# Transformer layer with convolved query-key projections, attention and a quantised linear map

A Trainium2 kernel in raw Bass, and a series of changes to it. Each change is traced through the code, then its result is given.

The first block walks eight chunks of 512 positions, building the query, key, value, tau and delta data and storing the split parts to DRAM, while early score units are already computed. A score unit is two matmuls into a pair of PSUM banks, which the vector engine reduces to row maxima in `mx`; `s_full` and `s_free` pass the banks back and forth. The pool engine folds the maxima, negates them and splits them into `nm_pad`, and they are stored as two extra rows of `q_set`. The second block runs 32 attention steps: `st` computes the transposed scores with those rows, the scalar engine applies `Exp`, and `pv_half` multiplies by the values. Score units for later steps run between these matmuls, and explicit semaphores order all engines and DMAs.

## The inputs

The reference program's inputs, by name, type and shape:

~~~text
L0_attn_x: float32 [2, 2048, 256]
L0_attn_Wq_w: float32 [256, 256]
L0_attn_Wq_b: float32 [256]
L0_attn_Wk_w: float32 [256, 256]
L0_attn_Wk_b: float32 [256]
L0_attn_Wv_w: float32 [256, 256]
L0_attn_Wv_b: float32 [256]
L0_attn_convq_w: float32 [256, 256, 3]
L0_attn_convq_b: float32 [256]
L0_attn_convk_w: float32 [256, 256, 3]
L0_attn_convk_b: float32 [256]
L0_attn_qproj_w: float32 [256, 512]
L0_attn_qproj_b: float32 [256]
L0_attn_kproj_w: float32 [256, 512]
L0_attn_kproj_b: float32 [256]
L0_attn_tau1_w: float32 [512, 1, 3]
L0_attn_tau1_b: float32 [512]
L0_attn_tau2_w: float32 [16, 512, 1]
L0_attn_tau2_b: float32 [16]
L0_attn_del1_w: float32 [512, 1, 3]
L0_attn_del1_b: float32 [512]
L0_attn_del2_w: float32 [16, 512, 1]
L0_attn_del2_b: float32 [16]
L0_attn_out_w: float32 [256, 256]
L0_attn_out_b: float32 [256]
L0_ffn_weight: float32 [256, 256]
L0_ffn_bias: float32 [256]
L0_ffn_delta_w: float32 [256, 8]
L0_ffn_delta_act: float32 [1]
~~~

## The kernel

This version passes the check below. Parts that the changes do not touch are left out, as marked.

~~~python
from contextlib import ExitStack
import concourse.bass as bass
from concourse import mybir
F32 = mybir.dt.float32
I32 = mybir.dt.int32
F32R = mybir.dt.float32r
BF16 = mybir.dt.bfloat16
ALU = mybir.AluOpType
ACT = mybir.ActivationFunctionType
AX = mybir.AxisListType
P = 128
NB, L, D = 2, 2048, 256
H, DK = 16, 16
CT = D // P
TAPS = 3
LP = L + TAPS - 1
CH = 512
NQ = L // CH
NCHUNK = NB * NQ
TT = CH // P
HG = 4
NG = NB * H // HG
NIT = NG * NQ
KT = L // P
HALF = P // 2
HH = HG // 2
K_PARTS = (0, 0, 1)
Q_PARTS = (0, 1, 0)
TERMS = len(K_PARTS)
ROW_AUG = TERMS * DK
ROW_MAX = ROW_AUG + 2
K_S = ROW_MAX
K_ST = ROW_MAX + 2
VW = DK + 1
ZW = 64
BLOCK = 32
NBLK = D // BLOCK
EPS = 1e-5
TINY = 1e-30
LN2 = 0.6931471805599453
ROOT_START = float(0x5F3759DF)
NEWTON = 3
EXPONENT = 0x7F800000
THREE = ((0, 0), (0, 1), (1, 0))
GROUP_DMAS = 2 * (TERMS + HH * TERMS + 1)
def chain(eng, sem, base=0):
    count = [0]
    def link(instruction):
        count[0] += 1
        instruction.then_inc(sem, 1)
        eng.wait_ge(sem, base + count[0])
    link.count = count
    return link
def high(eng, part, x):
    return eng.tensor_copy(part, x)
def low(eng, part, x, high_part):
    return eng.tensor_tensor(part, x, high_part.bitcast(F32), ALU.subtract)
# ... lines 58 to 76 left out
def layer_kernel(nc, t, out):
    dram = lambda name, shape, dt: nc.dram_tensor(name, shape, dt, kind="Internal").ap()
    k_parts = dram("k_parts", [2, NB, H, DK, L], F32)
    q_parts = dram("q_parts", [2, NB, H, DK, L], F32)
    delta_parts = dram("delta_parts", [2, NB, H, L], F32)
    tau_rows = dram("tau_rows", [NB, H, L], F32)
    att = dram("att", [NIT, P, CH], F32)
    max_rows = dram("max_rows", [NIT, BLOCK, P], F32)
    z_rows = dram("z_rows", [NCHUNK, HG, HG, CH], F32)
    rz_rows = dram("rz_rows", [NCHUNK, HG, HG, CH], F32)
    with ExitStack() as top:
        def sb(ctx, name, shape, dt=F32):
            return ctx.enter_context(nc.sbuf_tensor(name, shape, dt))
        def sem(name):
            return top.enter_context(nc.semaphore(name))
        ps = top.enter_context(nc.psum_tensor("ps", [P, 8, CH], F32))
# ... lines 93 to 101 left out
        dve_chain = sem("dve_chain")
        def group_load(eng, g, done, cols=slice(0, L)):
            b, h0 = g // (H // HG), g % (H // HG) * HG
            whole = [c for c in range(NQ) if cols.start <= c * CH < cols.stop]
            chunks = slice(whole[0], whole[-1] + 1)
            for half in range(2):
                base = HALF * half
                heads = slice(h0 + HH * half, h0 + HH * (half + 1))
                for r in range(TERMS):
                    rows = slice(base + DK * r, base + DK * (r + 1))
                    eng.dma_start(k_set[rows, g % 2, :, cols].bitcast(F32),
                                  k_parts[K_PARTS[r], b, heads, :, cols].rearrange("h d l -> d h l")).then_inc(done, 16)
                    for jh in range(HH):
                        eng.dma_start(q_set[rows, g % 2, chunks, jh, :].bitcast(F32),
                                      q_parts[Q_PARTS[r], b, heads.start + jh, :, cols].rearrange("d (c l) -> d c l", l=CH)).then_inc(done, 16)
                eng.dma_start(k_set[base + ROW_AUG:base + ROW_AUG + 2, g % 2, :, cols].bitcast(F32),
                              delta_parts[:, b, heads, cols]).then_inc(done, 16)
        loads_of = lambda groups: 16 * GROUP_DMAS * (NQ + groups - 1)
        UNITS = HH * TT * NQ
        LEAD = 24
        W_AT, FT_AT = (22, 0), (25, UNITS // 2)
        O_AT = {(28 + n, 8 * a + 5): ("o", n, a) for n in range(3) for a in range(TT)}
        items = []
        for j in range(NIT):
            for u in range(UNITS):
                items.append((j, u))
                if (j, u) == FT_AT:
                    items.append((j, "ft"))
                if (j, u) in O_AT:
                    items.append((j, O_AT[j, u]))
        FOLD_AHEAD = LEAD // 4
        FOLD_ORDER = [(qt, jh) for qt in range(TT) for jh in range(HH)]
        o_at = {u[1:]: s for s, (j, u) in enumerate(items) if (j, u) in [(k[0], v) for k, v in O_AT.items()]}
        SLOTS = 2 * KT
        s_bank = lambda s: 4 + 2 * (s % 2)
        warm_exp = sb(top, "warm_exp", [P, 1])
        mn = sb(top, "mn", [P, HG * TT])
        nm = sb(top, "nm", [P, HG * TT])
        nm_pad = sb(top, "nm_pad", [P, BLOCK], F32R)
        nm_parts = nm_pad[:].rearrange("p (a t r) -> p a t r", a=2, t=2)
        mx_folded, nm_max, nm_high, rows_out, rows_set = sem("mx_folded"), sem("nm_max"), sem("nm_high"), sem("rows_out"), sem("rows_set")
        ROWS_INC = 16 * 2
        mx = sb(top, "mx", [P, 2, 2, HH, TT, NQ])
        s_full, s_free = sem("s_full"), sem("s_free")
        nm_ready, group_loaded = sem("nm_ready"), sem("group_loaded")
        def rows_of(half, count):
            return slice(HALF * half, HALF * half + count)
        def place_of(j, u):
            if j == 0:
                return u % (HH * TT) // HH, u % HH, u // (HH * TT)
            return u // (HH * NQ), u // NQ % HH, u % NQ
        def s_unit(pe, s):
            j, u = items[s]
            if s >= 2:
                pe.wait_ge(s_free, s - 1)
            g = j // NQ
            qt, jh, kc = place_of(j, u)
            if j == 0 and (qt, jh) == (0, 0):
                pe.wait_ge(group_loaded, 16 * GROUP_DMAS * (kc + 1))
            if u == 0 and j % NQ == 0 and j > 0:
                pe.wait_ge(group_loaded, loads_of(g + 1))
            for half in range(2):
                r = rows_of(half, K_S)
                last = nc.tensor.matmul(ps[:, s_bank(s) + half, :], q_set[r, g % 2, j % NQ, jh, qt * P:(qt + 1) * P],
                                        k_set[r, g % 2, jh, kc * CH:(kc + 1) * CH], start=True, stop=True)
            last.then_inc(s_full, 1)
        def max_unit(dve, s):
            j, u = items[s]
            dve.wait_ge(s_full, s + 1)
            qt, jh, kc = place_of(j, u)
            b0 = s_bank(s)
            nc.vector.tensor_reduce(mx[:, j % 2, :, jh, qt, kc], ps[:, b0:b0 + 2, :], AX.X, ALU.max).then_inc(s_free, 1)
        unit_at = {(j,) + place_of(j, u): s for s, (j, u) in enumerate(items) if isinstance(u, int)}
        def fold(pool, j, n):
            qt, jh = FOLD_ORDER[n]
            done = 2 * (len(FOLD_ORDER) * j + n + 1)
            pool.wait_ge(s_free, unit_at[j, qt, jh, NQ - 1] + 1)
            rows = [((half * HH + jh) * TT + qt, mx[:, j % 2, half, jh, qt]) for half in range(2)]
            for r, parts in rows:
                nc.gpsimd.tensor_scalar(mn[:, r:r + 1], parts[:, 0:1], parts[:, 1:2], parts[:, 2:3], ALU.max, ALU.max).then_inc(mx_folded, 1)
            pool.wait_ge(mx_folded, done)
            for r, parts in rows:
                nc.gpsimd.tensor_scalar(nm[:, r:r + 1], mn[:, r:r + 1], parts[:, 3:4], -1.0, ALU.max, ALU.mult).then_inc(nm_max, 1)
        def split_max(pool, j):
            pool.wait_ge(nm_max, 2 * len(FOLD_ORDER) * (j + 1))
            if j > 0:
                pool.wait_ge(rows_out, 16 * j)
            cols = nm[:].rearrange("p (a r) -> p a r", a=2)
            high(nc.gpsimd, nm_parts[:, :, 0], cols).then_inc(nm_high, 1)
            pool.wait_ge(nm_high, j + 1)
            low(nc.gpsimd, nm_parts[:, :, 1], cols, nm_parts[:, :, 0]).then_inc(nm_ready, 1)
        def rows_store(sp, j):
            sp.wait_ge(nm_ready, j + 1)
            g = j // NQ
            sp.dma_start(max_rows[j].rearrange("r p -> p r"), nm_pad[:].bitcast(F32), allow_slow_non_contiguous=True).then_inc(rows_out, 16)
            sp.wait_ge(rows_out, 16 * (j + 1))
            for half in range(2):
                row = HALF * half + ROW_MAX
                sp.dma_start(q_set[row:row + 2, g % 2, j % NQ].bitcast(F32),
                             max_rows[j, BLOCK // 2 * half:BLOCK // 2 * (half + 1)].rearrange("(t j q) p -> t j (q p)", t=2, j=HH)).then_inc(rows_set, 16)
        early = top.enter_context(ExitStack())
        q_sp = sb(early, "q_sp", [P, CT, 2, CH], F32R)
        k_sp = sb(early, "k_sp", [P, CT, 2, CH], F32R)
        td = sb(early, "td", [48, CH])
        d_sp = sb(early, "d_sp", [48, 2, CH], F32R)
        x_c = sb(early, "x_c", [P, 2, CT, CH + TAPS - 1])
# ... lines 208 to 224 left out
        W_CONV, W_PROJ = 2 * CT * TAPS * D, 2 * 2 * CT * D
# ... lines 226 to 244 left out
        k_stored, q_stored = sem("k_stored"), sem("q_stored")
        d_stored, tau_stored, tau_loaded = sem("d_stored"), sem("tau_stored"), sem("tau_loaded")
        N_DW = 8
        v_bank = lambda n, v: 5 if (n, v) == (0, 1) else 2
        TD_BANK = 3
        COMBOS = [(k, c, r) for c in range(CT) for r in range(2) for k in range(2)]
        PAIR_AT = lambda *places: [2 * int(p in places) for p in range(15)]
        PRE_STEP = {2: PAIR_AT(10, 14)} | {n: PAIR_AT(6, 10, 14) for n in range(3, 7)} | {7: PAIR_AT(0, 2, 4, 6, 8, 10, 12)}
        DVE_PLACES = ((0, 1, 2), (3, 4, 5), (6,), (7, 8, 9), (10,), (11, 12, 13), (14,))
        pre_at, PRE = {}, 0
        for n, counts in PRE_STEP.items():
            for place, count in enumerate(counts):
                pre_at[n, place] = range(PRE, PRE + count)
                PRE += count
        def edges(n):
            q = n % NQ
            cols = [(0, slice(1 if q == 0 else 0, CH - 1 if q == NQ - 1 else CH))]
            if q == 0:
                cols.append((1, slice(0, 1)))
            if q == NQ - 1:
                cols.append((2, slice(CH - 1, CH)))
            return cols
# ... lines 267 to 269 left out
        with nc.Block() as block:
            @block.sync
            def _(sp):
                def store_parts(dst, src, n, o, done):
                    b, lo = n // NQ, n % NQ * CH
                    sp.dma_start(dst[:, b, 2 * HG * o:2 * HG * (o + 1), :, lo:lo + CH].rearrange("t h d l -> (h d) t l"),
                                 src[:, o].bitcast(F32)).then_inc(done, 16)
                for s in (1, 0):
                    side = "qk"[s]
# ... lines 279 to 287 left out
                for n in range(NCHUNK):
# ... lines 289 to 296 left out
                    if n > 0:
                        sp.wait_ge(q_evac, CT * n)
                    for o in range(CT):
                        src = tau_rows[b, 2 * HG * o:2 * HG * (o + 1), lo:lo + CH].unsqueeze(1).broadcast_to([2 * HG, DK, CH])
# ... lines 301 to 319 left out
            def _(pool):
                nc.gpsimd.memset(ident_f[:], 0.0).then_inc(ident_ready, 1)
                nc.gpsimd.memset(eps_col[:], EPS).then_inc(ident_ready, 1)
                pool.wait_ge(ident_ready, 2)
                nc.gpsimd.affine_select(out=ident_f[:], in_=ident_f[:], compare_op=ALU.not_equal, fill=1.0, base=0,
                                        pattern=[[-1, P]], channel_multiplier=1).then_inc(ident_ready, 1)
                def split_low(n):
                    pool.wait_ge(x_high, n + 1)
                    low(nc.gpsimd, x_p[:, n % 2, 1], x_c[:, n % 2], x_p[:, n % 2, 0]).then_inc(x_ready, 1)
                    pool.wait_ge(x_ready, n + 1)
                for n, ones in enumerate((k_set[:].bitcast(F32), q_set[:].bitcast(F32), v_all[:, :, :, DK:VW])):
                    if n == 2:
                        split_low(0)
                        pool.wait_ge(beta_full, 2)
                    nc.gpsimd.memset(ones, 1.0).then_inc(ones_set, 1)
                    pool.wait_ge(ones_set, n + 1)
                for n in range(NCHUNK):
                    if n + 1 < NCHUNK:
                        split_low(n + 1)
                    if n == NCHUNK - 1:
                        for group in range(len(FOLD_ORDER)):
                            fold(pool, 0, group)
                        split_max(pool, 0)
                        pool.wait_ge(nm_ready, 1)
                    pool.wait_ge(d_high, n + 1)
                    low(nc.gpsimd, d_sp[32:32 + H, 1], td[32:32 + H], d_sp[32:32 + H, 0]).then_inc(d_split, 1)
                    pool.wait_ge(d_split, n + 1)
                    for o in range(CT):
                        pool.wait_ge(q_high, CT * n + o + 1)
                        low(nc.gpsimd, q_sp[:, o, 1], qx[:, o], q_sp[:, o, 0]).then_inc(q_split, 1)
                        pool.wait_ge(q_split, CT * n + o + 1)
            @block.scalar
            def _(act):
# ... lines 353 to 394 left out
                for n in range(NCHUNK):
# ... lines 396 to 399 left out
                    nc.scalar.activation(td[0:H, :], ps[0:H, TD_BANK, :], ACT.Sigmoid, bias=pw_b[0:H, :])
                    nc.scalar.activation(td[32:32 + H, :], ps[32:32 + H, TD_BANK, :], ACT.Sigmoid, bias=pw_b[32:32 + H, :]).then_inc(td_ready, 1)
                    if n + 1 < NCHUNK:
                        middle(n + 1, range(4))
# ... lines 404 to 423 left out
            def _(dve):
                def tap(n, which, js):
                    for j in js:
                        k, c, r = COMBOS[j]
                        y_ = hid[:, k, c, r]
                        dve.wait_ge(mid_ready if which == 0 else tap_done, 8 * n + j + 1)
                        nc.vector.scalar_tensor_tensor(y_, x_c[:, n % 2, c, which:which + CH], dw_w[:, k, c, r, which:which + 1], y_, ALU.mult, ALU.add
                                                       ).then_inc(tap_done if which == 0 else conv_done, 1)
# ... lines 432 to 437 left out
                def v_bias(n, v):
                    dve.wait_ge(v_full, 2 * n + v + 1)
                    if n == 0:
                        dve.wait_ge(ones_set, 3)
                    nc.vector.tensor_tensor(
                        v_all[:, n * TT + 2 * v:n * TT + 2 * v + 2, :, 0:DK], ps[:, v_bank(n, v), :].rearrange("p (a h d) -> p a h d", a=2, h=H),
                        bv_bc[:].rearrange("p (h d) -> p h d", h=H).unsqueeze(1).broadcast_to([P, 2, H, DK]), ALU.add).then_inc(v_evac, 1)
                def q_scale(n, o):
                    dve.wait_ge(q_full, CT * n + o + 1)
                    dve.wait_ge(tau_loaded, 32 * (n + 1))
                    if n > 0:
                        dve.wait_ge(q_split, CT * n)
                    for which, cols in edges(n):
                        last = nc.vector.scalar_tensor_tensor(qx[:, o, cols], ps[:, o, cols], side_bias[:, 0, o, which:which + 1],
                                                              tau_r[:, o, cols], ALU.add, ALU.mult)
                    last.then_inc(q_evac, 1)
                def m_split(s, order):
                    for t_ in range(TAPS):
# ... lines 456 to 458 left out
                        if s == 0:
                            high(nc.vector, parts[0], src).then_inc(m_out, 1)
                            dve.wait_ge(m_out, 2 * n + 1)
                            low(nc.vector, parts[1], src, parts[0]).then_inc(m_out, 1)
                        else:
                            nc.vector.tensor_scalar(parts[0], src, DK ** -0.5, None, ALU.mult).then_inc(m_out, 1)
                            dve.wait_ge(m_out, 2 * n + 1)
                            nc.vector.scalar_tensor_tensor(parts[1], src, DK ** -0.5, parts[0].bitcast(F32), ALU.mult, ALU.subtract).then_inc(m_out, 1)
                link = chain(dve, dve_chain)
                def side_bias_of(s, order):
# ... lines 469 to 501 left out
                for o in range(CT):
                    k_lows(0, o)
                def pre_max(n, place):
                    for s in (s for p in DVE_PLACES[place] for s in pre_at.get((n, p), ())):
                        j, u = items[s]
                        max_unit(dve, s)
                for n in range(NCHUNK):
                    more = n + 1 < NCHUNK
                    if more:
                        tap(n + 1, 0, range(4))
                    pre_max(n, 0)
                    if n > 0:
                        k_lows(n, 0)
# ... lines 515 to 521 left out
                        side_bias_of(0, 1)
                        v_bias(n, 0)
                    pre_max(n, 2)
                    if more:
                        tap(n + 1, 2, range(4))
                    pre_max(n, 3)
                    v_bias(n, 1)
                    pre_max(n, 4)
                    if more:
                        tap(n + 1, 2, range(4, 8))
                    q_scale(n, 0)
                    pre_max(n, 5)
                    q_scale(n, 1)
                    pre_max(n, 6)
            @block.tensor
            def _(pe):
                half = lambda n: ps[:, n // 2, (n % 2) * D:(n % 2 + 1) * D]
                for order, s in enumerate((1, 0)):
                    pe.wait_ge(w_loaded[s], 32)
                    for t_ in range(TAPS):
# ... lines 542 to 555 left out
                def beta(s, order):
                    for o in range(CT):
                        cols = slice(P * o, P * (o + 1))
                        for k in range(TAPS):
                            group = [(d_t[:, s, c, k, cols], b_in[:, s, c:c + 1]) for c in range(CT)]
                            if k == 1:
                                group += [(proj[:, s, CT + m, cols], b_conv[:, s, m:m + 1]) for m in range(CT)]
                            for n, (w, v) in enumerate(group):
                                last = nc.tensor.matmul(ps[:, 6 + order, o * 3 + k:o * 3 + k + 1], w, v, start=(n == 0), stop=(n == len(group) - 1))
                    last.then_inc(beta_full, 1)
                def project(n, side, o, done, place):
                    terms = [(c, tap, k) for c in range(CT) for tap in range(TAPS) for k in THREE]
                    for m, (c, tap, (kw, kx_)) in enumerate(terms):
                        mm = nc.tensor.matmul(ps[:, o, :], m_p[:, kw, side, c, tap, P * o:P * (o + 1)], x_p[:, n % 2, kx_, c, tap:tap + CH],
                                              start=(m == 0), stop=(m == len(terms) - 1))
                        if m == len(terms) - 1:
                            mm.then_inc(done, 1)
                        if m % 6 == 5:
                            pre_scores(n, place + m // 6)
                def values(n, v):
                    if n > 0:
                        pe.wait_ge(v_evac, 2 * n + v)
                    for a in range(2):
                        terms = [(c, k) for c in range(CT) for k in THREE]
                        lo = 1 + (2 * v + a) * P
                        for m, (c, (kx_, kw)) in enumerate(terms):
                            last = nc.tensor.matmul(ps[:, v_bank(n, v), D * a:D * (a + 1)], x_p[:, n % 2, kx_, c, lo:lo + P],
                                                    wv_p[:, kw, c, :], start=(m == 0), stop=(m == len(terms) - 1))
                    last.then_inc(v_full, 1)
                def pointwise(n):
                    if n > 0:
                        pe.wait_ge(td_ready, n)
                    for j, (k, c, r) in enumerate(COMBOS):
                        pe.wait_ge(gelu_done, 8 * n + j + 1)
                        last = nc.tensor.matmul(ps[32 * k:32 * k + H, TD_BANK, :], pw_w[:, k, 2 * c + r, :], hid[:, k, c, r, :],
                                                start=(j < 2), stop=(j >= 6))
                    last.then_inc(td_full, 1)
                def pre_scores(n, place):
                    for s in pre_at.get((n, place), ()):
                        s_unit(pe, s)
                beta(1, 0)
                pe.wait_ge(m_out, 2 * TAPS)
                for n in range(NCHUNK):
                    pe.wait_ge(x_ready, n + 1)
                    for o in range(CT):
                        if n > 0:
                            pe.wait_ge(q_evac, CT * (n - 1) + o + 1)
                        project(n, 1, o, k_full, 3 * o)
                    if n == 0:
# ... lines 605 to 609 left out
                        pe.wait_ge(dw_loaded, 16 * N_DW)
                        pointwise(0)
                    pe.wait_ge(k_split, CT * n + 1)
                    project(n, 0, 0, q_full, 7)
                    if n == 0:
                        beta(0, 1)
                    values(n, 1)
                    pre_scores(n, 10)
                    pe.wait_ge(k_split, CT * n + 2)
                    project(n, 0, 1, q_full, 11)
                    if n + 1 < NCHUNK:
                        pointwise(n + 1)
                    pre_scores(n, 14)
        early.close()
        fw = sb(top, "fw", [P, CT, D])
        fw_p = sb(top, "fw_p", [P, 2, CT, D], F32R)
        wo_t = sb(top, "wo_t", [P, CT, D])
        ident_b = sb(top, "ident_b", [P, P], BF16)
        ones3 = sb(top, "ones3", [P, P], BF16)
        bias3 = sb(top, "bias3", [P, 2, 2, D], BF16)
# ... lines 630 to 637 left out
        CD = TT * D
# ... lines 639 to 644 left out
        A_INC = 16 * (HG + CT)
        Z_SETS = ((0, NQ), (NQ, NQ + 2), (NQ + 2, NQ + 3), (NQ + 3, NCHUNK))
        z_set_of = lambda n: next(k for k, (lo, hi) in enumerate(Z_SETS) if lo <= n < hi)
        def z_load(sp, k):
            for n in range(*Z_SETS[k]):
                sp.dma_start(z[:, n], z_rows[n].rearrange("g h (s e) -> (g h s) e", e=ZW)).then_inc(z_loaded[k], 16)
        def z_reciprocal(dve, k):
            lo, hi = Z_SETS[k]
            dve.wait_ge(z_loaded[k], 16 * (hi - lo))
            nc.vector.reciprocal(rz[:, lo:hi], z[:, lo:hi]).then_inc(z_ready, 1)
# ... lines 655 to 658 left out
        def chunk_load(sp, n):
            p, k = n % 2, z_set_of(n)
            sp.dma_start(x_in[:, p], t["x"][n * CH:(n + 1) * CH, :].rearrange("(a p) d -> p a d", p=P)).then_inc(x_in_loaded[p], 16)
            for g in range(HG):
                i = n // NQ * (HG * NQ) + g * NQ + n % NQ
                half = slice(64 * (g % 2), 64 * (g % 2) + 64)
                src = att[i].rearrange("(h r) q -> h r q", h=HG)[:, 0:DK, :]
                sp.dma_start(a_t[p][half, g // 2, :], src).then_inc(a_loaded[p], 16)
            sp.wait_ge(z_stored[k], 16 * (Z_SETS[k][1] - Z_SETS[k][0]))
            for c in range(CT):
                src = rz_rows[n, 2 * c:2 * (c + 1)].rearrange("g h q -> (g h) q").unsqueeze(1).broadcast_to([2 * HG, DK, CH])
                sp.dma_start(r_t[p][:, c, :], src).then_inc(a_loaded[p], 16)
        with ExitStack() as s3:
# ... lines 672 to 678 left out
            EARLY, BY_DVE = 3, 5
# ... lines 680 to 702 left out
            AHEAD = 2
            E_BUFS = 4
            ST_BUFS = 3
# ... lines 706 to 718 left out
            TILES = KT * HG
            Z_AT = NIT // NB
            LAST = (NIT - 1) * KT
            PROJECT_AT = {x0 + a: (n, a) for n, x0 in ((3, LAST - 3), (4, LAST + 1), (5, LAST + 10)) for a in range(TT)}
            PVW = CH // 2
            st_bank = lambda n: 1 + n % ST_BUFS
            with nc.Block() as block:
                @block.tensor
                def _(pe):
# ... lines 728 to 736 left out
                    def s_item(s):
                        j, u = items[s]
                        if isinstance(u, tuple):
                            n, a = u[1:]
                            pe.wait_ge(s_free, s - 1)
                            if a == 0:
                                loaded(n)
                            if (n, a) == (0, 0):
                                pe.wait_ge(bias_ready, 1)
                            block_of(ps[:, s_bank(s), 0:D], n % 2, a).then_inc(s_full, 1)
                            return
                        if u == "ft":
                            pe.wait_ge(s_free, s - 1)
                            pe.wait_ge(fq_ready, 1)
                            for c in range(CT):
                                for o in range(CT):
                                    last = nc.tensor.transpose(ps[:, s_bank(s), c * D + o * P:c * D + (o + 1) * P], w_quant[:, o, P * c:P * (c + 1)], ident_f[:])
                            last.then_inc(s_full, 1)
                            return
                        s_unit(pe, s)
                    def st(x, jh):
                        i, kt = x // KT, x % KT
                        g = i // NQ
                        if kt == 0 and jh == 0:
                            pe.wait_ge(rows_set, ROWS_INC * (i + 1))
                        for half in range(2):
                            n = HG * x + HH * jh + half
                            if n >= ST_BUFS:
                                pe.wait_ge(e_ready, n - ST_BUFS + 1)
                            r = rows_of(half, K_ST)
                            nc.tensor.matmul(ps[:, st_bank(n), :], k_set[r, g % 2, jh, kt * P:(kt + 1) * P],
                                             q_set[r, g % 2, i % NQ, jh, :], start=True, stop=True).then_inc(st_full, 1)
                    def pv_half(i, kt, part):
                        x = KT * i + kt
                        if part == 0:
                            if kt == 0 and i > 0:
                                pe.wait_ge(att_evac, i)
                            if i % NQ == 0 and kt % 4 == 0:
                                pe.wait_ge(v_ready, 4 * (i // NQ) + kt // 4 + 1)
                            pe.wait_ge(e_ready, HG * (x + 1))
                        for h in range(HG):
                            last = nc.tensor.matmul(ps[32 * h:32 * (h + 1), 0, PVW * part:PVW * (part + 1)], v_grp[:, kt, h, :],
# ... lines 779 to 782 left out
                    def project(n, a):
                        if a == 0:
                            loaded(n)
                            if n < 5:
                                pe.wait_ge(s_free, len(items))
                            elif n == 5:
                                pe.wait_ge(y_ready, 4)
                            elif n == 7:
                                pe.wait_ge(y_ready, 7)
                        last = block_of(tok(o_bank(n), a), n % 2, a)
                        if a % 2:
                            last.then_inc(o_full, 1)
                    def transposed(n):
                        pe.wait_ge(xq_ready, n + 1)
                        if n == 0:
                            pe.wait_ge(e_ready, NIT * TILES)
                        if n == 1:
                            pe.wait_ge(att_evac, NIT)
                        if n >= 2:
                            pe.wait_ge(t_evac, 2 * n - 2)
# ... lines 803 to 822 left out
                            for c in range(CT):
                                for part in range(2):
                                    last = nc.tensor.matmul(tok(f_bank(n), a), xq_t[:, n % 2, a, c, :], fw_p[:, part, c, :], start=False,
                                                            stop=(c == CT - 1 and part == 1), skip_group_check=True)
                            if a % 2:
                                last.then_inc(f_full, 1)
                    for x in range(AHEAD):
                        for jh in range(HH):
                            st(x, jh)
                    issued = PRE
                    for i in range(NIT):
                        goal = items.index((i + 2, LEAD)) if i + 2 < NIT else len(items)
                        due = goal - issued
                        slots = SLOTS * 5 // 8 if i == NIT - 2 else SLOTS
                        first = issued
                        for k in range(KT):
# ... lines 839 to 858 left out
                def _(act):
                    def root_of(k, n):
                        act.wait_ge(mean[k], n + 1 if k else n + 1 - BY_DVE)
                        nc.scalar.activation(std[:, k, n], mv[:, k, n, :, 1], ACT.Sqrt, bias=eps_col[:]).then_inc(root[k], 1)
                    def norm(k, n, bank0, dst, done):
                        act.wait_ge(affine[k], n + 1 if k else n + 1 - BY_DVE)
                        for a in range(TT):
                            last = nc.scalar.activation(dst[:, a], tok(bank0, a), ACT.Identity, scale=rstd[:, k, n, a:a + 1], bias=shift[:, k, n, a:a + 1])
                        last.then_inc(done, 1)
                    def finish(n):
                        if n >= 2:
                            act.wait_ge(out_stored[n % 2], 16 * (n // 2))
                        norm(1, n, f_bank(n), o_sb[:, n % 2], out_ready)
                    def turn(n):
                        for k in range(2):
# ... lines 874 to 876 left out
                            nc.scalar.activation(xq_t[:, n % 2, 2 * k:2 * k + 2].rearrange("p a c q -> p (a c q)"),
                                                 ps[:, t_bank(n), :].bitcast(BF16)[:, 2 * k * D:2 * (k + 1) * D], ACT.Copy).then_inc(t_evac, 1)
                    def evacuate(i):
                        act.wait_ge(pv_done, KT * (i + 1))
                        if i > 0:
                            act.wait_ge(att_stored, 32 * i)
                        nc.scalar.activation(ev[:], ps[:, 0, :], ACT.Copy).then_inc(att_evac, 1)
                    for x in range(NIT * KT):
                        i, kt = x // KT, x % KT
                        if x >= E_BUFS:
                            act.wait_ge(pv_done, x - E_BUFS + 1)
                        for jh in range(HH):
                            for half in range(2):
                                n = HG * x + HH * jh + half
                                h = HH * half + jh
                                act.wait_ge(st_full, n + 1)
                                nc.scalar.activation(e[:, x % E_BUFS, h * CH:(h + 1) * CH], ps[:, st_bank(n), :], ACT.Exp).then_inc(e_ready, 1)
                            if i > 0 and kt == AHEAD - 1 and jh == 0:
                                evacuate(i - 1)
# ... lines 896 to 922 left out
                def _(dve):
# ... lines 924 to 928 left out
                    def run_items(first, last):
                        for s in range(first, last):
                            j, u = items[s]
                            if u == "ft":
                                dve.wait_ge(s_full, s + 1)
                                dve.wait_ge(fd_exp, 2)
                                link = chain(dve, chain_fw)
                                link(nc.vector.tensor_scalar(fw[:], ps[:, s_bank(s), :].rearrange("p (i o) -> p i o", i=CT), act_factor[:], 0.25, ALU.mult, ALU.mult))
                                nc.vector.engine_nop().then_inc(s_free, 1)
                                link(high(nc.vector, fw_p[:, 0], fw[:]))
                                low(nc.vector, fw_p[:, 1], fw[:], fw_p[:, 0]).then_inc(fw_ready, 1)
                                continue
                            if isinstance(u, tuple):
                                n, a = u[1:]
                                dve.wait_ge(s_full, s + 1)
                                if n == 2:
                                    dve.wait_ge(v_ready, 4 * NG)
                                nc.vector.tensor_copy(y_of[n][:, a], ps[:, s_bank(s), 0:D]).then_inc(s_free, 1)
                                dve.wait_ge(s_free, s + 1)
                                norm_link(0, nc.vector.bn_stats(stats[:, 0, n, a], y_of[n][:, a]))
                                continue
                            if (j, u) == (Z_AT + 3, 0):
                                z_reciprocal(dve, 0)
                            if u == 0 and j >= 2:
                                dve.wait_ge(nm_max, 2 * len(FOLD_ORDER) * (j - 1))
                            max_unit(dve, s)
                    W_STEP = 6
                    w_first = items.index(W_AT)
                    cursor = [w_first]
                    run_items(PRE, w_first)
                    dve.wait_ge(ffn_loaded, 16 * 4)
                    dve.wait_ge(bias_ready, 1)
                    w_link = chain(dve, chain_w)
                    def link_and_run(instruction):
                        w_link(instruction)
                        run_items(cursor[0], cursor[0] + W_STEP)
# ... lines 965 to 985 left out
                    def gathered(k, n):
                        for a in range(TT):
                            last = nc.vector.bn_aggr(mv[:, k, n, a], stats[:, k, n, a])
                        if k == 1 or n >= BY_DVE:
                            last.then_inc(mean[k], 1)
                        else:
                            norm_link(k, last)
                    def scale_shift(k, n):
                        dve.wait_ge(root[k], n + 1 if k else n + 1 - BY_DVE)
                        norm_link(k, nc.vector.reciprocal(rstd[:, k, n], std[:, k, n]))
                        nc.vector.scalar_tensor_tensor(shift[:, k, n], mv[:, k, n, :, 0], -1.0, rstd[:, k, n], ALU.mult, ALU.mult).then_inc(affine[k], 1)
                    def inverse_roots(lo, hi):
                        var, r, v = std[:, 0, lo:hi], rstd[:, 0, lo:hi], shift[:, 0, lo:hi]
                        def link(instruction):
                            norm_link(0, instruction)
                            pace()
                        link(nc.vector.tensor_scalar(var, mv[:, 0, lo:hi, :, 1], EPS, None, ALU.add))
                        link(nc.vector.tensor_scalar(r.bitcast(I32), var.bitcast(I32), -0.5, ROOT_START, ALU.mult, ALU.add))
                        for _ in range(NEWTON):
                            link(nc.vector.scalar_tensor_tensor(v, r, -0.5, var, ALU.mult, ALU.mult))
                            link(nc.vector.tensor_tensor(v, v, r, ALU.mult))
                            link(nc.vector.scalar_tensor_tensor(r, v, 1.5, r, ALU.add, ALU.mult))
                        link(nc.vector.scalar_tensor_tensor(v, mv[:, 0, lo:hi, :, 0], -1.0, r, ALU.mult, ALU.mult))
# ... lines 1009 to 1027 left out
                    def lift(n):
                        link(nc.vector.tensor_tensor(work[:], work[:], scr[:], ALU.add))
                    def settle(n):
                        link(nc.vector.tensor_tensor(work[:], work[:], scr[:], ALU.subtract))
                        if n >= 4:
                            dve.wait_ge(t_full, n - 3)
                        nc.vector.tensor_tensor(blocks(xq_of[n % 4]), blocks(work[:]), wide(p2), ALU.mult).then_inc(xq_ready, 1)
                        dve.wait_ge(xq_ready, n + 1)
                    def rounds(n):
                        lift(n)
                        settle(n)
                    def normalised(n):
                        for a in range(TT):
                            src = y_of[n][:, a] if n < EARLY else tok(o_bank(n), a)
                            last = nc.vector.tensor_scalar(y_of[n][:, a], src, rstd[:, 0, n, a:a + 1], shift[:, 0, n, a:a + 1], ALU.mult, ALU.add)
                        last.then_inc(y_ready, 1)
# ... lines 1044 to 1053 left out
                    steps(0)
                    rounds(0)
                    pace_step[0] = 0
                    run_items(cursor[0], len(items))
                    gathered(0, 1)
                    gathered(0, 2)
                    z_reciprocal(dve, 1)
                    inverse_roots(1, EARLY)
                    normalised(1)
                    scales(1)
                    steps(1)
                    rounds(1)
                    z_reciprocal(dve, 2)
# ... lines 1067 to 1116 left out
                def _(pool):
                    def refill(g, c):
                        b, h0 = g // (H // HG), g % (H // HG) * HG
                        nc.gpsimd.tensor_copy(v_grp[:, 4 * c:4 * (c + 1), :, 0:VW],
                                              v_all[:, b * KT + 4 * c:b * KT + 4 * (c + 1), h0:h0 + HG, :]).then_inc(v_ready, 1)
                    def biases():
                        pool.wait_ge(ffn_loaded, 16 * 4)
                        link = chain(pool, bias_cut)
                        link(nc.gpsimd.memset(bias3[:], 0.0))
                        link(nc.gpsimd.memset(ones3[:], 0.0))
                        link(nc.gpsimd.tensor_copy(ident_b[:], ident_f[:]))
                        for k, row in enumerate((0, 32, 64)):
                            link(nc.gpsimd.memset(ones3[row:row + 1], 1.0))
                            for r in range(2):
                                link(nc.gpsimd.tensor_copy(bias3[row:row + 1, :, r], bias_in[row:row + 1]))
                            if k < 2:
                                link(nc.gpsimd.tensor_copy(cut[:], bias_in[:]))
                                link(nc.gpsimd.tensor_copy(cut_f[:], cut[:]))
                                link(nc.gpsimd.tensor_tensor(bias_in[:], bias_in[:], cut_f[:], ALU.subtract))
                        pool.sem_inc(bias_ready, 1)
                    def normalise(n):
                        p = n % 2
                        pool.wait_ge(a_loaded[p], A_INC * (n // 2 + 1))
                        nc.gpsimd.tensor_tensor(a_t[p], a_t[p], r_t[p], ALU.mult).then_inc(a_norm, 1)
                    nc.gpsimd.memset(v_grp[:], 0.0).then_inc(v_zero, 1)
                    pool.wait_ge(v_zero, 1)
                    for c in range(4):
                        refill(0, c)
                    biases()
                    for group in range(FOLD_AHEAD):
                        fold(pool, 1, group)
                    for i in range(NIT):
                        g = i // NQ
                        if i == Z_AT + 8:
                            normalise(0)
                            normalise(1)
                        if i in (NIT - 4, NIT - 3):
                            normalise(i - (NIT - 4) + 2)
                        for c in range(4):
                            for group in (FOLD_AHEAD + 2 * c, FOLD_AHEAD + 2 * c + 1):
                                j = i + 1 + group // len(FOLD_ORDER)
                                if j < NIT:
                                    fold(pool, j, group % len(FOLD_ORDER))
                                if group == len(FOLD_ORDER) - 1 and j < NIT:
                                    split_max(pool, j)
                            if i % NQ == NQ - 1 and i + 1 < NIT:
                                pool.wait_ge(pv_done, KT * i + 4 * (c + 1))
                                refill(g + 1, c)
                    for n in range(4, NCHUNK):
                        normalise(n)
                @block.sync
                def _(sp):
# ... lines 1169 to 1176 left out
                    def next_load(n):
                        if n - 2 < EARLY:
                            sp.wait_ge(s_free, o_at[n - 2, TT - 1] + 1)
                        else:
                            sp.wait_ge(o_full, 2 * (n - 2 - EARLY) + 2)
# ... lines 1182 to 1189 left out
                    for i in range(NIT):
# ... lines 1191 to 1212 left out
                        if i == NIT - 2:
                            z_store(sp, 1)
                            next_load(4)
                    sp.wait_ge(att_stored, 32 * (NIT - 1))
                    z_load(sp, 2)
                    next_load(5)
# ... lines 1219 to 1232 left out
def kernel(**inputs):
# ... lines 1234 to 1256 left out
    t = {k[3:]: nc.dram_tensor(k, v.shape, mybir.dt.from_np(v.dtype), kind="ExternalInput").ap() for k, v in arrays.items()}
    out = nc.dram_tensor("out", (NB * L, D), F32, kind="ExternalOutput").ap()
# ... lines 1259 to 1262 left out
~~~

## The check

Each version is built for the chip and then run in the instruction-level simulator with its race detector on. The run must end, and the outputs must be finite and agree with the reference within bounds. A version can fail by a data race (a PSUM bank conflict among them), a semaphore race, a deadlock, NaN or inf, wrong values, a read of memory that it has not written, or a refusal by the build. The simulator fills memory that was never written with NaN and refuses most reads of bytes that still belong to an earlier tile.

## Change 1, to the kernel above

This one passes the check and is taken as given; later changes start from it.

~~~diff
--- before.py
+++ after.py
@@ -81,7 +81,6 @@
     delta_parts = dram("delta_parts", [2, NB, H, L], F32)
     tau_rows = dram("tau_rows", [NB, H, L], F32)
     att = dram("att", [NIT, P, CH], F32)
-    max_rows = dram("max_rows", [NIT, BLOCK, P], F32)
     z_rows = dram("z_rows", [NCHUNK, HG, HG, CH], F32)
     rz_rows = dram("rz_rows", [NCHUNK, HG, HG, CH], F32)
     with ExitStack() as top:
@@ -118,7 +117,8 @@
                               delta_parts[:, b, heads, cols]).then_inc(done, 16)
         loads_of = lambda groups: 16 * GROUP_DMAS * (NQ + groups - 1)
         UNITS = HH * TT * NQ
-        LEAD = 24
+        LEAD = 14
+        DEFER = 2
         W_AT, FT_AT = (22, 0), (25, UNITS // 2)
         O_AT = {(28 + n, 8 * a + 5): ("o", n, a) for n in range(3) for a in range(TT)}
         items = []
@@ -139,8 +139,9 @@
         nm = sb(top, "nm", [P, HG * TT])
         nm_pad = sb(top, "nm_pad", [P, BLOCK], F32R)
         nm_parts = nm_pad[:].rearrange("p (a t r) -> p a t r", a=2, t=2)
-        mx_folded, nm_max, nm_high, rows_out, rows_set = sem("mx_folded"), sem("nm_max"), sem("nm_high"), sem("rows_out"), sem("rows_set")
-        ROWS_INC = 16 * 2
+        nm_rows = sb(top, "nm_rows", [P, BLOCK], F32R)
+        mx_folded, nm_max, nm_high, nm_turned, rows_set = sem("mx_folded"), sem("nm_max"), sem("nm_high"), sem("nm_turned"), sem("rows_set")
+        ROWS_INC = 16 * 2 * (P // BLOCK)
         mx = sb(top, "mx", [P, 2, 2, HH, TT, NQ])
         s_full, s_free = sem("s_full"), sem("s_free")
         nm_ready, group_loaded = sem("nm_ready"), sem("group_loaded")
@@ -185,20 +186,25 @@
         def split_max(pool, j):
             pool.wait_ge(nm_max, 2 * len(FOLD_ORDER) * (j + 1))
             if j > 0:
-                pool.wait_ge(rows_out, 16 * j)
+                pool.wait_ge(nm_turned, j)
             cols = nm[:].rearrange("p (a r) -> p a r", a=2)
             high(nc.gpsimd, nm_parts[:, :, 0], cols).then_inc(nm_high, 1)
             pool.wait_ge(nm_high, j + 1)
             low(nc.gpsimd, nm_parts[:, :, 1], cols, nm_parts[:, :, 0]).then_inc(nm_ready, 1)
+        def rows_turn(dve, j):
+            dve.wait_ge(nm_ready, j + 1)
+            if j > 0:
+                dve.wait_ge(rows_set, j * ROWS_INC)
+            nc.vector.transpose(nm_rows[:].bitcast(F32), nm_pad[:].bitcast(F32)).then_inc(nm_turned, 1)
         def rows_store(sp, j):
-            sp.wait_ge(nm_ready, j + 1)
+            sp.wait_ge(nm_turned, j + 1)
             g = j // NQ
-            sp.dma_start(max_rows[j].rearrange("r p -> p r"), nm_pad[:].bitcast(F32), allow_slow_non_contiguous=True).then_inc(rows_out, 16)
-            sp.wait_ge(rows_out, 16 * (j + 1))
             for half in range(2):
                 row = HALF * half + ROW_MAX
-                sp.dma_start(q_set[row:row + 2, g % 2, j % NQ].bitcast(F32),
-                             max_rows[j, BLOCK // 2 * half:BLOCK // 2 * (half + 1)].rearrange("(t j q) p -> t j (q p)", t=2, j=HH)).then_inc(rows_set, 16)
+                rows = q_set[row:row + 2, g % 2, j % NQ].rearrange("t j (q l) -> t (j q) l", q=TT)
+                for b in range(P // BLOCK):
+                    first = BLOCK * b + BLOCK // 2 * half
+                    sp.dma_start(rows[:, :, BLOCK * b:BLOCK * (b + 1)].bitcast(F32), nm_rows[first:first + BLOCK // 2, :].bitcast(F32)).then_inc(rows_set, 16)
         early = top.enter_context(ExitStack())
         q_sp = sb(early, "q_sp", [P, CT, 2, CH], F32R)
         k_sp = sb(early, "k_sp", [P, CT, 2, CH], F32R)
@@ -505,6 +511,8 @@
                     for s in (s for p in DVE_PLACES[place] for s in pre_at.get((n, p), ())):
                         j, u = items[s]
                         max_unit(dve, s)
+                        if u == DEFER - 1 and j > 0:
+                            rows_turn(dve, j - 1)
                 for n in range(NCHUNK):
                     more = n + 1 < NCHUNK
                     if more:
@@ -952,6 +960,8 @@
                             if u == 0 and j >= 2:
                                 dve.wait_ge(nm_max, 2 * len(FOLD_ORDER) * (j - 1))
                             max_unit(dve, s)
+                            if u == DEFER - 1:
+                                rows_turn(dve, j - 1)
                     W_STEP = 6
                     w_first = items.index(W_AT)
                     cursor = [w_first]
@@ -1057,6 +1067,7 @@
                     run_items(cursor[0], len(items))
                     gathered(0, 1)
                     gathered(0, 2)
+                    rows_turn(dve, NIT - 1)
                     z_reciprocal(dve, 1)
                     inverse_roots(1, EARLY)
                     normalised(1)
~~~

## Change 2, on top of change 1

~~~diff
--- before.py
+++ after.py
@@ -117,7 +117,7 @@
                               delta_parts[:, b, heads, cols]).then_inc(done, 16)
         loads_of = lambda groups: 16 * GROUP_DMAS * (NQ + groups - 1)
         UNITS = HH * TT * NQ
-        LEAD = 14
+        LEAD = 18
         DEFER = 2
         W_AT, FT_AT = (22, 0), (25, UNITS // 2)
         O_AT = {(28 + n, 8 * a + 5): ("o", n, a) for n in range(3) for a in range(TT)}
@@ -255,7 +255,7 @@
         TD_BANK = 3
         COMBOS = [(k, c, r) for c in range(CT) for r in range(2) for k in range(2)]
         PAIR_AT = lambda *places: [2 * int(p in places) for p in range(15)]
-        PRE_STEP = {2: PAIR_AT(10, 14)} | {n: PAIR_AT(6, 10, 14) for n in range(3, 7)} | {7: PAIR_AT(0, 2, 4, 6, 8, 10, 12)}
+        PRE_STEP = {2: PAIR_AT(10, 14), 3: PAIR_AT(6, 10, 14)} | {n: PAIR_AT(3, 6, 10, 14) for n in range(4, 7)} | {7: PAIR_AT(0, 2, 4, 6, 8, 10, 12, 14)}
         DVE_PLACES = ((0, 1, 2), (3, 4, 5), (6,), (7, 8, 9), (10,), (11, 12, 13), (14,))
         pre_at, PRE = {}, 0
         for n, counts in PRE_STEP.items():
@@ -958,7 +958,7 @@
                             if (j, u) == (Z_AT + 3, 0):
                                 z_reciprocal(dve, 0)
                             if u == 0 and j >= 2:
-                                dve.wait_ge(nm_max, 2 * len(FOLD_ORDER) * (j - 1))
+                                dve.wait_ge(nm_max, HG * TT * (j - 1))
                             max_unit(dve, s)
                             if u == DEFER - 1:
                                 rows_turn(dve, j - 1)
~~~

`LEAD` goes to 18, `PRE_STEP` places more score units in the first block and at earlier steps, and one `nm_max` bound is respelled. Two things are to be checked: whether `group_loaded` can reach the count each earlier `s_unit` awaits without that unit's own progress, and whether the pool engine can reach `split_max(pool, 0)` without vector work queued behind `rows_turn(dve, 0)`.

`place_of(0, u)` gives kc = u // 8, so in step 0 only units 0, 8, 16 and 24 wait for `group_loaded`, at 320·(kc + 1). The new counts for chunks 2 to 7 are 4, 6, 8, 8, 8 and 16. Units 16 and 24 move to place 14 of n = 4 and n = 5. Their data come from `project` and `q_scale` of chunks 2 and 3, two chunks earlier. Place 14 ends PE's chunk and `pre_max(n, 6)` ends the vector engine's, so no such work of chunks up to n is queued behind the unit. In this block the pool reads `s_free` only at n = 7, so the unit's progress is not in that chain.

Unit 33, which is (1, 1), falls at place 14 of n = 6, so `rows_turn(dve, 0)` closes vector chunk 6. The pool must first finish its chunk 6, and `q_scale(6, 0)` and `q_scale(6, 1)` stand before `pre_max(6, 6)`. Its eight folds need `s_free` up to 32, passed before unit 33, and `split_max(pool, 0)` awaits no `nm_turned`.

`FOLD_AHEAD` is 4; its prelude needs unit 47, below `PRE` = 50. In the second block group 7 now falls at c = 1, so at most one refill, a quarter of the `pv_done` counts, stands ahead of `split_max(pool, j - 1)` in iteration j−2, and PE stalls at (j, 4), past half of that iteration's units. `HG * TT` is 16, the old bound.

Verdict: it passes the check.

Result: the version passed the check.

## Change 3, on top of change 1

~~~diff
--- before.py
+++ after.py
@@ -166,6 +166,9 @@
                 last = nc.tensor.matmul(ps[:, s_bank(s) + half, :], q_set[r, g % 2, j % NQ, jh, qt * P:(qt + 1) * P],
                                         k_set[r, g % 2, jh, kc * CH:(kc + 1) * CH], start=True, stop=True)
             last.then_inc(s_full, 1)
+        def unread(bank, half):
+            r = rows_of(half, K_S)
+            nc.tensor.matmul(ps[:, bank, :], q_set[r, 0, 0, 0, 0:P], k_set[r, 0, 0, 0:CH], start=True, stop=True)
         def max_unit(dve, s):
             j, u = items[s]
             dve.wait_ge(s_full, s + 1)
@@ -255,13 +258,14 @@
         TD_BANK = 3
         COMBOS = [(k, c, r) for c in range(CT) for r in range(2) for k in range(2)]
         PAIR_AT = lambda *places: [2 * int(p in places) for p in range(15)]
-        PRE_STEP = {2: PAIR_AT(10, 14)} | {n: PAIR_AT(6, 10, 14) for n in range(3, 7)} | {7: PAIR_AT(0, 2, 4, 6, 8, 10, 12)}
+        PRE_STEP = {2: PAIR_AT(10, 14)} | {n: PAIR_AT(6, 10, 14) for n in range(3, 7)} | {7: PAIR_AT(0, 2, 4, 6, 8, 10, 12, 14)}
         DVE_PLACES = ((0, 1, 2), (3, 4, 5), (6,), (7, 8, 9), (10,), (11, 12, 13), (14,))
         pre_at, PRE = {}, 0
         for n, counts in PRE_STEP.items():
             for place, count in enumerate(counts):
                 pre_at[n, place] = range(PRE, PRE + count)
                 PRE += count
+        MAX_FROM = PRE - PRE_STEP[NCHUNK - 1][-1]
         def edges(n):
             q = n % NQ
             cols = [(0, slice(1 if q == 0 else 0, CH - 1 if q == NQ - 1 else CH))]
@@ -533,14 +537,18 @@
                     if more:
                         tap(n + 1, 2, range(4))
                     pre_max(n, 3)
-                    v_bias(n, 1)
+                    if more:
+                        v_bias(n, 1)
                     pre_max(n, 4)
                     if more:
                         tap(n + 1, 2, range(4, 8))
                     q_scale(n, 0)
                     pre_max(n, 5)
                     q_scale(n, 1)
-                    pre_max(n, 6)
+                    if more:
+                        pre_max(n, 6)
+                    else:
+                        v_bias(n, 1)
             @block.tensor
             def _(pe):
                 half = lambda n: ps[:, n // 2, (n % 2) * D:(n % 2 + 1) * D]
@@ -621,13 +629,20 @@
                     project(n, 0, 0, q_full, 7)
                     if n == 0:
                         beta(0, 1)
-                    values(n, 1)
+                    if n + 1 < NCHUNK:
+                        values(n, 1)
                     pre_scores(n, 10)
                     pe.wait_ge(k_split, CT * n + 2)
                     project(n, 0, 1, q_full, 11)
                     if n + 1 < NCHUNK:
                         pointwise(n + 1)
+                    else:
+                        values(n, 1)
                     pre_scores(n, 14)
+                pe.wait_ge(q_evac, CT * NCHUNK)
+                for _ in range(8):
+                    for half in range(2):
+                        unread(half, half)
         early.close()
         fw = sb(top, "fw", [P, CT, D])
         fw_p = sb(top, "fw_p", [P, 2, CT, D], F32R)
@@ -834,10 +849,15 @@
                                                             stop=(c == CT - 1 and part == 1), skip_group_check=True)
                             if a % 2:
                                 last.then_inc(f_full, 1)
+                    issued = PRE
                     for x in range(AHEAD):
                         for jh in range(HH):
                             st(x, jh)
-                    issued = PRE
+                            for n in range(4 if x == 0 else 2):
+                                unread(0, n % 2)
+                            if jh == 1:
+                                s_item(issued)
+                                issued += 1
                     for i in range(NIT):
                         goal = items.index((i + 2, LEAD)) if i + 2 < NIT else len(items)
                         due = goal - issued
@@ -965,7 +985,7 @@
                     W_STEP = 6
                     w_first = items.index(W_AT)
                     cursor = [w_first]
-                    run_items(PRE, w_first)
+                    run_items(MAX_FROM, w_first)
                     dve.wait_ge(ffn_loaded, 16 * 4)
                     dve.wait_ge(bias_ready, 1)
                     w_link = chain(dve, chain_w)
~~~

The last `values` and `v_bias` move later, a further score pair is issued in the first block but reduced in the second, and `unread` adds matmuls with unused results. Two things are to be checked: whether the `unread` matmuls that alternate halves into bank 0 are ordered against each other, and whether each score unit is reduced exactly once across `pre_max` and `run_items(MAX_FROM, w_first)`.

`unread(bank, half)` takes rows 0–49 or 64–113 of `q_set` and `k_set`, so the two halves are row tiles at partitions 0 and 64. Each call writes 512 columns on all 128 partitions of one bank. `s_unit` gives its halves `s_bank(s) + half`, and the rounds that end the first block use `unread(half, half)`: different banks. In the second block, right after `st(0, 0)`, `unread(0, n % 2)` writes bank 0 from half 0 and then bank 0 from half 1, with no increment or wait between them.

Sharing PE's queue does not separate them. The Trainium skill, "PSUM — Partial Sum Buffer", states that different row tiles cannot access one bank at the same time, that software must synchronise them, and that such writes into one bank quadrant raise a collision. Nobody reading the values changes nothing.

The score units hold: `PRE` is 44 and `MAX_FROM` 42. At n = 7 the vector engine runs `v_bias(n, 1)` in place of `pre_max(n, 6)`, and units 42 and 43 are reduced once, by `run_items`. The race is on bank 0.

Verdict: it fails with a data race.

Result: the version failed with a data race.

~~~text
PsumBankConflict: PSUM bank conflict (core 0): PE WRITE(ps) and the earlier PE WRITE(ps) both use PSUM bank 0, partitions 0-31, and nothing orders them: the earlier instruction is PE instruction #1019 and engine PE is only synchronized with PE instructions through #1016. PSUM collision: two Tensor Engine matmuls from different row tiles (stationary operands at SBUF partitions 0 and 64, tiling mode 64x128) write the same PSUM bank quadrant (partitions 0-127 and 0-127) without ordering. The PE array runs different row tiles of one tiling mode concurrently; on trn2 this is NRT error 1004 (PSUM_COLLISION) at 4 or more fp32 columns per matmul and silently wrong sums at 1-2 columns. Order the two with a semaphore wait, or put them on different banks. (neuron-cc's scheduler fences such pairs, in a pass concourse does not run; Tile serializes the accesses to each PSUM bank.)
[cut]
~~~

## Change 4, on top of change 1

~~~diff
--- before.py
+++ after.py
@@ -166,6 +166,9 @@
                 last = nc.tensor.matmul(ps[:, s_bank(s) + half, :], q_set[r, g % 2, j % NQ, jh, qt * P:(qt + 1) * P],
                                         k_set[r, g % 2, jh, kc * CH:(kc + 1) * CH], start=True, stop=True)
             last.then_inc(s_full, 1)
+        def unread(bank, half):
+            r = rows_of(half, K_S)
+            nc.tensor.matmul(ps[:, bank, :], q_set[r, 0, 0, 0, 0:P], k_set[r, 0, 0, 0:CH], start=True, stop=True)
         def max_unit(dve, s):
             j, u = items[s]
             dve.wait_ge(s_full, s + 1)
@@ -255,13 +258,14 @@
         TD_BANK = 3
         COMBOS = [(k, c, r) for c in range(CT) for r in range(2) for k in range(2)]
         PAIR_AT = lambda *places: [2 * int(p in places) for p in range(15)]
-        PRE_STEP = {2: PAIR_AT(10, 14)} | {n: PAIR_AT(6, 10, 14) for n in range(3, 7)} | {7: PAIR_AT(0, 2, 4, 6, 8, 10, 12)}
+        PRE_STEP = {2: PAIR_AT(10, 14)} | {n: PAIR_AT(6, 10, 14) for n in range(3, 7)} | {7: PAIR_AT(0, 2, 4, 6, 8, 10, 12, 14)}
         DVE_PLACES = ((0, 1, 2), (3, 4, 5), (6,), (7, 8, 9), (10,), (11, 12, 13), (14,))
         pre_at, PRE = {}, 0
         for n, counts in PRE_STEP.items():
             for place, count in enumerate(counts):
                 pre_at[n, place] = range(PRE, PRE + count)
                 PRE += count
+        MAX_FROM = PRE - PRE_STEP[NCHUNK - 1][-1]
         def edges(n):
             q = n % NQ
             cols = [(0, slice(1 if q == 0 else 0, CH - 1 if q == NQ - 1 else CH))]
@@ -533,7 +537,8 @@
                     if more:
                         tap(n + 1, 2, range(4))
                     pre_max(n, 3)
-                    v_bias(n, 1)
+                    if more:
+                        v_bias(n, 1)
                     pre_max(n, 4)
                     if more:
                         tap(n + 1, 2, range(4, 8))
@@ -621,13 +626,20 @@
                     project(n, 0, 0, q_full, 7)
                     if n == 0:
                         beta(0, 1)
-                    values(n, 1)
+                    if n + 1 < NCHUNK:
+                        values(n, 1)
                     pre_scores(n, 10)
                     pe.wait_ge(k_split, CT * n + 2)
                     project(n, 0, 1, q_full, 11)
                     if n + 1 < NCHUNK:
                         pointwise(n + 1)
+                    else:
+                        values(n, 1)
                     pre_scores(n, 14)
+                pe.wait_ge(q_evac, CT * NCHUNK)
+                for _ in range(8):
+                    for half in range(2):
+                        unread(half, half)
         early.close()
         fw = sb(top, "fw", [P, CT, D])
         fw_p = sb(top, "fw_p", [P, 2, CT, D], F32R)
@@ -834,10 +846,15 @@
                                                             stop=(c == CT - 1 and part == 1), skip_group_check=True)
                             if a % 2:
                                 last.then_inc(f_full, 1)
+                    issued = PRE
                     for x in range(AHEAD):
                         for jh in range(HH):
                             st(x, jh)
-                    issued = PRE
+                            for _ in range(4 if x == 0 else 2):
+                                unread(0, 0)
+                            if jh == 1:
+                                s_item(issued)
+                                issued += 1
                     for i in range(NIT):
                         goal = items.index((i + 2, LEAD)) if i + 2 < NIT else len(items)
                         due = goal - issued
@@ -965,7 +982,7 @@
                     W_STEP = 6
                     w_first = items.index(W_AT)
                     cursor = [w_first]
-                    run_items(PRE, w_first)
+                    run_items(MAX_FROM, w_first)
                     dve.wait_ge(ffn_loaded, 16 * 4)
                     dve.wait_ge(bias_ready, 1)
                     w_link = chain(dve, chain_w)
~~~

The last `values` is issued later, a further score pair joins the first block, `run_items` starts at `MAX_FROM`, and `unread` adds matmuls with unused results. Two things are to be checked: whether every result of `values` is carried into `v_all` by a `v_bias`, and whether each score unit is reduced exactly once, so that `s_free` counts the units whose banks are free.

`values(7, 1)` now follows `project(7, 0, 1)`; its wait for 15 on `v_evac` is met by `v_bias(7, 0)`, and it fills bank 2. `v_bias(n, 1)` stands under `if more:`, which is false at n = 7. Tiles 30 and 31 of `v_all`, columns `0:DK`, are therefore never written by a `v_bias`. Their first reader is `refill(4, 3)` at i = 15, so this fault is met late.

`PRE` is 44 and `MAX_FROM` 42. The vector engine still calls `pre_max(n, 6)` at n = 7, which reduces units 42 and 43, and `s_free` ends the first block at 44. `run_items(MAX_FROM, w_first)` then starts at 42 again. Its wait for 43 on `s_full` already holds, so it reads banks 4 and 5 a second time.

After `st(0, 1)` PE calls `s_item(44)`, whose banks are also 4 and 5. Its wait for 43 on `s_free` was satisfied in the first block. Nothing orders this write to bank 4 against the repeated read of unit 42. By the Trainium skill, "PSUM — Partial Sum Buffer", two engines on one bank and quadrant collide. This is the second block's first score unit.

Verdict: it fails with a data race.

Result: the version failed with a data race.

~~~text
PsumBankConflict: PSUM bank conflict (core 0): PE WRITE(ps) and the earlier DVE READ(ps) both use PSUM bank 4, partitions 0-31, and nothing orders them: the earlier instruction is DVE instruction #272 and engine PE is only synchronized with DVE instructions through #271. Two engines may not access one 2048-byte PSUM bank within the same 32-partition quadrant at the same time, reads included and whether or not their bytes overlap (here partitions 0-127 on DVE and 0-127 on PE): the bank is one single-ported RAM per partition and the hardware does not arbitrate. On trn2 the NEFF runs to completion and NRT reports TRAINIUM_NC_ERROR_TYPE_PSUM_COLLISION (NRT_EXEC_COMPLETED_WITH_ERR, code 1004), a colliding read can return corrupted data and a colliding Activation or DVE write is mostly dropped; measured for every pairing of a PE write, an Activation read or write and a DVE read or write in one block, clean across quadrants and across banks. Order the two with a semaphore wait, or put them on different banks. (neuron-cc's scheduler fences such pairs, in a pass concourse does not run; Tile serializes the accesses to each PSUM bank.)
[cut]
~~~
